# GPSIMD start-up fills given waits on their own semaphore, in a software-pipelined pre-norm attention and spline-FFN kernel

A Trainium2 kernel in raw Bass, reviewed for correctness before it was run.

## The reference

~~~python
import numpy as np
import jax
import jax.numpy as jnp
def _softmax(x, axis=-1):
    return jax.nn.softmax(x, axis=axis)
def _gelu(x):
    return jax.nn.gelu(x, approximate=True)
def _silu(x):
    return jax.nn.silu(x)
def _sigmoid(x):
    return jax.nn.sigmoid(x)
def _layernorm(x, axis=-1, eps=1e-05):
    m = jnp.mean(x, axis=axis, keepdims=True)
    v = jnp.var(x, axis=axis, keepdims=True)
    return (x - m) / jnp.sqrt(v + eps)
def _scatter_add(tgt, idx, src, axis=0):
    return tgt.at[idx].add(src)
def _segment_sum(src, seg, n):
    return jax.ops.segment_sum(src, seg, n)
kernel_name = 'mk_seq_preln_d1_jaxref_r8_788ef5'
def setup_inputs(seed: int=0):
    np.random.seed(seed)
    _w = jnp.asarray
    def _L0_attn_setup():
        import jax, jax.numpy as jnp
        import numpy as np
        DIM = 256
        N_HEADS = 16
        HEAD_DIM = DIM // N_HEADS
        WINDOW = 32
        B, S = (2, 256)
        key = jax.random.key(seed)
        kx, kq, kk, kv, ko = jax.random.split(key, 5)
        bound = 1.0 / np.sqrt(DIM)
        x = jax.random.normal(kx, (B, S, DIM), dtype=jnp.float32)
        wq = jax.random.uniform(kq, (DIM, DIM), jnp.float32, -bound, bound)
        wk = jax.random.uniform(kk, (DIM, DIM), jnp.float32, -bound, bound)
        wv = jax.random.uniform(kv, (DIM, DIM), jnp.float32, -bound, bound)
        wo = jax.random.uniform(ko, (DIM, DIM), jnp.float32, -bound, bound)
        return {'x': x, 'wq': wq, 'wk': wk, 'wv': wv, 'wo': wo}
    _L0_attn_in = _L0_attn_setup()
    def _L0_ffn_setup():
        import jax, jax.numpy as jnp
        import numpy as np
        HIDDEN = 256
        INTER = 1024
        COMPRESSION = 128.9
        def _n_ctrl(out_size, in_size):
            return max(16, int(out_size * in_size / COMPRESSION))
        def _catmull_rom_grid(n_ctrl, n_samples):
            t = np.linspace(0.0, n_ctrl - 1.0, n_samples, dtype=np.float64)
            i = np.clip(np.floor(t).astype(np.int64), 0, n_ctrl - 2)
            f = (t - i).astype(np.float32)
            idx = np.stack([np.clip(i + k, 0, n_ctrl - 1) for k in (-1, 0, 1, 2)], axis=0)
            return (jnp.asarray(idx.astype(np.int32)), jnp.asarray(f))
        def spline_reconstruct(control_points, out_size, in_size):
            n = out_size * in_size
            idx, f = _catmull_rom_grid(control_points.shape[0], n)
            p0, p1, p2, p3 = (control_points[idx[0]], control_points[idx[1]], control_points[idx[2]], control_points[idx[3]])
            f2 = f * f
            f3 = f2 * f
            w = 0.5 * (2.0 * p1 + (p2 - p0) * f + (2.0 * p0 - 5.0 * p1 + 4.0 * p2 - p3) * f2 + (3.0 * p1 - p0 - 3.0 * p2 + p3) * f3)
            return w.reshape(out_size, in_size)
        key = jax.random.key(seed)
        k0, k1, k2, k3 = jax.random.split(key, 4)
        hidden_states = jax.random.normal(k0, (4, 256, HIDDEN), dtype=jnp.float32)
        gate_cp = jax.random.normal(k1, (_n_ctrl(INTER, HIDDEN),), dtype=jnp.float32) * 0.02
        up_cp = jax.random.normal(k2, (_n_ctrl(INTER, HIDDEN),), dtype=jnp.float32) * 0.02
        down_cp = jax.random.normal(k3, (_n_ctrl(HIDDEN, INTER),), dtype=jnp.float32) * 0.02
        return {'hidden_states': hidden_states, 'gate_cp': gate_cp, 'up_cp': up_cp, 'down_cp': down_cp}
    _L0_ffn_in = _L0_ffn_setup()
    _d = {'L0_attn_x': _L0_attn_in['x'], 'L0_attn_wq': _L0_attn_in['wq'], 'L0_attn_wk': _L0_attn_in['wk'], 'L0_attn_wv': _L0_attn_in['wv'], 'L0_attn_wo': _L0_attn_in['wo'], 'L0_ffn_gate_cp': _L0_ffn_in['gate_cp'], 'L0_ffn_up_cp': _L0_ffn_in['up_cp'], 'L0_ffn_down_cp': _L0_ffn_in['down_cp']}
    _x0 = _d['L0_attn_x']
    _d['L0_attn_x'] = jax.random.normal(jax.random.fold_in(jax.random.key(seed), 1), (16, 256, 256), dtype=_x0.dtype)
    del _x0
    return _d
def reference(L0_attn_x, L0_attn_wq, L0_attn_wk, L0_attn_wv, L0_attn_wo, L0_ffn_gate_cp, L0_ffn_up_cp, L0_ffn_down_cp):
    def _L0_attn_ref(x, wq, wk, wv, wo):
        import jax, jax.numpy as jnp
        import numpy as np
        DIM = 256
        N_HEADS = 16
        HEAD_DIM = DIM // N_HEADS
        WINDOW = 32
        B, S = (2, 256)
        b, s, d = x.shape
        scale = HEAD_DIM ** (-0.5)
        q = (x @ wq.T).reshape(b, s, N_HEADS, HEAD_DIM)
        k = (x @ wk.T).reshape(b, s, N_HEADS, HEAD_DIM)
        v = (x @ wv.T).reshape(b, s, N_HEADS, HEAD_DIM)
        scores = jnp.einsum('bihd,bjhd->bhij', q, k) * scale
        idx = jnp.arange(s)
        mask = idx[None, :] - idx[:, None] > WINDOW // 2
        scores = jnp.where(mask[None, None, :, :], -jnp.inf, scores)
        attn = jax.nn.softmax(scores, axis=-1)
        out = jnp.einsum('bhij,bjhd->bihd', attn, v).reshape(b, s, d)
        return out @ wo.T
    def _L0_ffn_ref(hidden_states, gate_cp, up_cp, down_cp):
        import jax, jax.numpy as jnp
        import numpy as np
        HIDDEN = 256
        INTER = 1024
        COMPRESSION = 128.9
        def _n_ctrl(out_size, in_size):
            return max(16, int(out_size * in_size / COMPRESSION))
        def _catmull_rom_grid(n_ctrl, n_samples):
            t = np.linspace(0.0, n_ctrl - 1.0, n_samples, dtype=np.float64)
            i = np.clip(np.floor(t).astype(np.int64), 0, n_ctrl - 2)
            f = (t - i).astype(np.float32)
            idx = np.stack([np.clip(i + k, 0, n_ctrl - 1) for k in (-1, 0, 1, 2)], axis=0)
            return (jnp.asarray(idx.astype(np.int32)), jnp.asarray(f))
        def spline_reconstruct(control_points, out_size, in_size):
            n = out_size * in_size
            idx, f = _catmull_rom_grid(control_points.shape[0], n)
            p0, p1, p2, p3 = (control_points[idx[0]], control_points[idx[1]], control_points[idx[2]], control_points[idx[3]])
            f2 = f * f
            f3 = f2 * f
            w = 0.5 * (2.0 * p1 + (p2 - p0) * f + (2.0 * p0 - 5.0 * p1 + 4.0 * p2 - p3) * f2 + (3.0 * p1 - p0 - 3.0 * p2 + p3) * f3)
            return w.reshape(out_size, in_size)
        gate_w = spline_reconstruct(gate_cp, INTER, HIDDEN)
        up_w = spline_reconstruct(up_cp, INTER, HIDDEN)
        down_w = spline_reconstruct(down_cp, HIDDEN, INTER)
        gate = jnp.einsum('bsh,ih->bsi', hidden_states, gate_w)
        up = jnp.einsum('bsh,ih->bsi', hidden_states, up_w)
        inter = jax.nn.silu(gate) * up
        return jnp.einsum('bsi,hi->bsh', inter, down_w)
    x = L0_attn_x
    x = x + _L0_attn_ref(_layernorm(x, axis=-1), L0_attn_wq, L0_attn_wk, L0_attn_wv, L0_attn_wo)
    x = x + _L0_ffn_ref(_layernorm(x, axis=-1), L0_ffn_gate_cp, L0_ffn_up_cp, L0_ffn_down_cp)
    return x
_drawn_inputs = setup_inputs
def setup_inputs(seed=0):
    import zlib
    import numpy as np
    out = dict(_drawn_inputs(seed))
    spreads = {}
    factors = {'L0_attn_wq': 4.059, 'L0_attn_wk': 3.93, 'L0_ffn_up_cp': 3.12, 'L0_ffn_down_cp': 3.291}
    for name, (base, spread) in spreads.items():
        noise = np.random.default_rng([zlib.crc32(name.encode()), seed]).standard_normal(out[name].shape)
        drawn = base * np.exp(spread * noise) if base else spread * noise
        out[name] = jnp.asarray(drawn.astype(out[name].dtype))
    for name, factor in factors.items():
        out[name] = (out[name] * factor).astype(out[name].dtype)
    return out
~~~

## The kernel before

This version failed with a data race:

~~~text
RaceCondition: Serialization hazard (Pool instruction with Q7 core 2 writing SBUF partitions 32-47 then Pool instruction with Q7 core 0 writing SBUF partitions 32-47): the earlier instruction is Pool instruction #5 and engine Pool is only synchronized with Pool instructions through #4 when the current instruction issues; two Q7 cores both reading, or both writing, the same 16 SBUF partitions at the same time can corrupt data and hang the Pool engine (seen on trn2 hardware). Make the Pool engine wait for the earlier instruction's completion before it issues the current one.
Earlier instruction:
I-443 :  PL Memset out=[dt.float32@HALF_set:[[2, 128], [1, 2]]] mode=Const constant=3204448256  update:S[filled]++1
Current instruction:
I-444 :  PL Memset out=[dt.float32@KS_set+131072:[[4096, 32], [1, 4096]]] mode=Const constant=1065353216  update:S[filled]++1
~~~

~~~python
from contextlib import ExitStack
import numpy as np
import concourse.bass as bass
from concourse import mybir
F32 = mybir.dt.float32
F32R = mybir.dt.float32r
BF16 = mybir.dt.bfloat16
ALU = mybir.AluOpType
ACT = mybir.ActivationFunctionType
AX = mybir.AxisListType
B, S, D = 16, 256, 256
H, DH = 16, 16
INTER = 1024
WINDOW = 32
AHEAD = WINDOW // 2
EPS = 1e-5
SCALE = DH ** -0.5
NEG = -1e30
SEQS = 2
T = SEQS * S
TURNS = B // SEQS
TT = T // 128
KB = D // 128
IB = INTER // 128
NP = H // 2
NG = H // 4
J1 = 128 - AHEAD
W1 = S - J1
W0 = 128 + AHEAD
SW = S + W1
STACK = 64
MROW = 3 * DH
DMA = 16
COMPRESSION = 128.9
NW = INTER * D
NC = max(16, int(NW / COMPRESSION))
NQ = NW // 128
TAPS, POWERS = 5, 4
CHUNKS = 3 * NQ // 512
def spline_grid():
    step = (NC - 1.0) / (NW - 1.0)
    first = np.clip(np.floor(np.arange(NQ) * 128 * step).astype(np.int64), 0, NC - 2)
    psi = np.arange(NQ) * 128 * step - first - 1.0
    return step, first, psi
STEP, FIRST, PSI = spline_grid()
COLUMNS = (np.arange(NQ).reshape(INTER, KB).T.reshape(-1), np.arange(NQ).reshape(D, IB).T.reshape(-1))
COLUMNS = (COLUMNS[0], COLUMNS[0], COLUMNS[1])
def spline_tables():
    p = np.arange(128) * STEP
    smooth = 0.5 * np.array([[0, 0, 2, 0, 0], [0, -1, 0, 1, 0], [-1, 4, -5, 2, 0], [-1, 3, -3, 1, 0]], np.float64)
    jump = 0.5 * np.array([[1, -2, 0, 2, -1], [1, -4, 6, -4, 1]], np.float64)
    binomial = ((1, 0, 0, 0), (1, 1, 0, 0), (1, 2, 1, 0), (1, 3, 3, 1))
    rows = np.zeros((3, 32, 2, 128), np.float64)
    for r in range(TAPS):
        for j in range(POWERS):
            for part, table in ((0, jump), (1, smooth)):
                for k in range(j, len(table)):
                    rows[:, r * POWERS + j, part] += table[k, r] * binomial[k][j] * p ** (k - j)
    rows[2] *= 0.5
    powers = np.zeros((3, 32, NQ), np.float64)
    for m in range(3):
        for j in range(POWERS):
            powers[m, j:TAPS * POWERS:POWERS] = PSI[COLUMNS[m]] ** j
    over = np.maximum(PSI[None, :] + p[:, None], 0.0) ** 2
    return (rows.reshape(96, -1).astype(np.float32), powers.reshape(96, -1).astype(np.float32),
            over.astype(np.float32))
PERIOD = 62.0
def steps_of_turn():
    out = [("x", 0, -59), ("la", 0, -55), ("la", 1, -53.5), ("lb", 0, -53), ("lb", 1, -52),
           ("zt", 0, -50), ("zt", 1, -48.5), ("ld", 0, -31), ("mt", 0, -5.5), ("ld", 1, -2.5), ("v", 0, 2),
           ("v", 1, 3.5), ("xr", 0, 8), ("xr", 1, 20), ("mt", 1, 25.5)]
    out += [("qk", i, -45 + 3 * i) for i in range(4)]
    for s in range(SEQS):
        out += [("s1", s * NP + p, 31 * s - 26 + 2.6 * p) for p in range(NP)]
        out += [("sc", s * NP + p, 31 * s + 3.9 * p) for p in range(NP)]
        out += [("ot", 2 * s, 31 * s + 34), ("ot", 2 * s + 1, 31 * s + 35.2), ("on", s, 31 * s + 38),
                ("wo", s, 31 * s + 41), ("ma", s, 31 * s + 43.5), ("mb", s, 31 * s + 45.5)]
    out += [("av", g, 7.8 * g + 8.1) for g in range(2 * NG)]
    out += [("z2", 0, 77.5), ("z2", 1, 80)]
    out += [("ga", ib, 83 + 3.7 * ib) for ib in range(IB)]
    out += [("up", ib, 84.85 + 3.7 * ib) for ib in range(IB)]
    out += [("ic", ib, 86.4 + 3.7 * ib) for ib in range(IB)]
    out += [("dn", i, 116 + 2.9 * i) for i in range(2 * TT)]
    out += [("y", 0, 128.5), ("y", 1, 140)]
    return out
def all_steps():
    out = [(t * PERIOD + at, what, t, n) for t in range(TURNS) for what, n, at in steps_of_turn()]
    out += [(-70, "raw", 0, 0), (-51, "split", 0, 0), (-47, "tap", 0, 0)]
    out += [((-33, -30.5, -28)[u] if u < 3 else -27 + 6.5 * (u - 2), "ws", 0, u) for u in range(CHUNKS)]
    return [i[1:] for i in sorted(out, key=lambda i: i[0])]
STEPS = all_steps()
def count_steps():
    seen, out = {}, {}
    for what, t, n in STEPS:
        seen[what] = seen.get(what, 0) + 1
        out[what, t, n] = seen[what]
    return out
COUNT = count_steps()
def nth(what, t, n):
    return COUNT[what, t, n] if t >= 0 else 0
RING = ("zt", "qk", "v", "mt", "av", "ot", "on", "wo", "z2", "ga", "up", "dn")
PAIRS = ("s1", "sc", "ws")
def opens_bank(what, n):
    return what in RING and not (what == "dn" and n % 4)
RING_USES = [i for i in STEPS if opens_bank(i[0], i[2])]
PAIR_USES = [i for i in STEPS if i[0] in PAIRS]
PLACE = {i: k for uses in (RING_USES, PAIR_USES) for k, i in enumerate(uses)}
def build(nc, x, wqk, wv, wo, points, powers, rows, over, ident, identb, upper, out):
    ctx = ExitStack()
    with ctx:
        def sb(name, shape, dt=F32):
            return ctx.enter_context(nc.sbuf_tensor(name, shape, dt))
        def sem(name):
            return ctx.enter_context(nc.semaphore(name))
        ID = sb("ID", [128, 128])
        IDB = sb("IDB", [128, 128], BF16)
        UP = sb("UP", [128, 256], BF16)
        WQKh = sb("WQKh", [128, KB, 2 * D], F32R)
        WQKl = sb("WQKl", [128, KB, 2 * D], F32R)
        WV = sb("WV", [128, KB, 2 * D], F32R)
        WO = sb("WO", [128, KB, 2 * D], F32R)
        WGUh = sb("WGUh", [128, 2, KB, INTER], F32R)
        WGUl = sb("WGUl", [128, 2, KB, INTER], F32R)
        WD = sb("WD", [128, IB, 2 * D], F32R)
        X = sb("X", [128, TT, D])
        X1 = [sb(f"X1{i}", [128, TT, D]) for i in range(2)]
        Z = sb("Z", [128, TT, D])
        ST, MV, VE, RSTD = ([sb(f"{n}{i}", [128, TT] + w) for i in range(2)]
                            for n, w in (("ST", [6]), ("MV", [2]), ("VE", []), ("RSTD", [])))
        HALF = sb("HALF", [128, SEQS])
        ZT = sb("ZT", [128, 2, KB, T], F32R)
        YT = sb("YT", [128, 2, KB, T], F32R)
        OTT = sb("OTT", [128, 2, KB, S], F32R)
        QM = sb("QM", [128, SEQS, NP, S], F32R)
        KS = sb("KS", [128, SEQS, NP, S], F32R)
        QKS = [sb(f"QKS{i}", [128, 2, T], F32R) for i in range(3)]
        V = sb("V", [128, TT, H, 2, DH])
        M = sb("M", [128, SEQS, 2, H])
        P = sb("P", [128, 2, 4, SW])
        OT = sb("OT", [128, NG, S])
        R = sb("R", [128, H])
        MT = sb("MT", [H, S], F32R)
        STAGED = [q[:, :, :] for q in QKS] + [
            X[:, :, :].rearrange("p j d -> p (j d)").rearrange("p (a t) -> p a t", a=2).bitcast(F32R)]
        RAW = P[:, :, :, :].rearrange("p a b c -> p (a b c)")
        with ExitStack() as early:
            TAP = early.enter_context(nc.sbuf_tensor("TAP", [96, NQ], F32))
            POWER = early.enter_context(nc.sbuf_tensor("POWER", [96, NQ], F32))
            OVER = early.enter_context(nc.sbuf_tensor("OVER", [128, NQ], F32))
            W = early.enter_context(nc.sbuf_tensor("W", [128, 4, 512], F32))
            ROWS = early.enter_context(nc.sbuf_tensor("ROWS", [96, 2, 128], F32))
        IN = sb("IN", [128, IB, 2, T], F32R)
        GU = sb("GU", [128, 2, T])
        ring = [ctx.enter_context(nc.psum_tensor(f"ring{i}", [128, 512], F32)) for i in range(4)]
        pairs = [ctx.enter_context(nc.psum_tensor(f"pair{i}", [128, 2, 512], F32)) for i in range(2)]
        const_loaded, raw_loaded, points_loaded, x_loaded = map(sem, (
            "const_loaded", "raw_loaded", "points_loaded", "x_loaded"))
        qk_loaded, m_loaded = ([sem(f"{n}{s}") for s in range(SEQS)] for n in ("qk_loaded", "m_loaded"))
        xr_loaded, y_stored = ([[sem(f"{n}{i}{s}") for s in range(SEQS)] for i in range(2)]
                               for n in ("xr_loaded", "y_stored"))
        filled, raw_high, raw_low, tapped, ws_over, ws_sum, ws_high, ws_low = map(sem, (
            "filled", "raw_high", "raw_low", "tapped", "ws_over", "ws_sum", "ws_high", "ws_low"))
        zt_made, qk_made, v_made, s1_made, mt_made, sc_made, av_made, ot_made, on_made, wo_made, z2_made = map(sem, (
            "zt_made", "qk_made", "v_made", "s1_made", "mt_made", "sc_made", "av_made", "ot_made", "on_made",
            "wo_made", "z2_made"))
        ga_made, up_made, dn_made, ws_made = map(sem, ("ga_made", "up_made", "dn_made", "ws_made"))
        zt_high, qk_high, v_done, exp_done, av_done, on_high, z2_high, tanh_done, in_high = map(sem, (
            "zt_high", "qk_high", "v_done", "exp_done", "av_done", "on_high", "z2_high", "tanh_done", "in_high"))
        zt_low, qk_low, max_done, mt_done, recip_done, ot_done, on_low, wo_done, z2_low, ga_done, up_done, y_done = map(
            sem, ("zt_low", "qk_low", "max_done", "mt_done", "recip_done", "ot_done", "on_low", "wo_done", "z2_low",
                  "ga_done", "up_done", "y_done"))
        stats_done, mean_done, var_done, rstd_done, norm_done = ([sem(f"{n}{i}") for i in range(2)] for n in (
            "stats_done", "mean_done", "var_done", "rstd_done", "norm_done"))
        sel_done, in_low = map(sem, ("sel_done", "in_low"))
        N_QK, N_M = 12 * DMA, 2 * DMA
        def emptied(step):
            what, t, n = step
            if what == "dn":
                return y_done, nth("y", t, n // 4)
            done = {"zt": zt_low, "qk": qk_low, "v": v_done, "mt": mt_done, "av": av_done, "ot": ot_done, "on": on_low,
                    "wo": wo_done, "z2": z2_low, "ga": ga_done, "up": up_done, "s1": max_done, "sc": exp_done,
                    "ws": ws_sum}[what]
            return done, nth(*step)
        def bank(what, t, n):
            return ring[PLACE[what, t, n - n % 4 if what == "dn" else n] % 4]
        def pair(what, t, n):
            return pairs[PLACE[what, t, n] % 2]
        def halves(bk):
            return bk[:].rearrange("p (k t) -> p k t", k=2)
        def seq(buf, part, s):
            return buf[:, part, :, s * S:(s + 1) * S]
        def raw(i, n):
            return RAW[:, i * KB * D:(i + n) * KB * D].rearrange("p (k c) -> p k c", k=KB)
        def spline_part(u, part):
            m, j = divmod(u, 4)
            if m < 2:
                return (WGUh, WGUl)[part][:, m, j // 2, j % 2 * 512:(j % 2 + 1) * 512]
            return WD[:, 2 * j:2 * j + 2, part * D:(part + 1) * D]
        def spline_over(u):
            m, j = divmod(u, 4)
            if m < 2:
                return OVER[:].rearrange("p (o k) -> p k o", k=KB)[:, j // 2, j % 2 * 512:(j % 2 + 1) * 512]
            return OVER[:].rearrange("p (h i) -> p i h", i=IB)[:, 2 * j:2 * j + 2, :]
        def shaped(ap, u):
            return ap if u < 8 else ap.rearrange("p (a n) -> p a n", a=2)
        block = ctx.enter_context(nc.Block())
        @block.sync
        def _(sp):
            def tokens(dram, t, s, n):
                a = t * T + s * S
                return dram[a:a + n, :].rearrange("(j p) d -> p j d", p=128)
            for what, t, n in STEPS:
                if what == "raw":
                    sp.dma_start(X[:], tokens(x, 0, 0, T)).then_inc(x_loaded, DMA)
                    sp.dma_start(ID[:], ident).then_inc(const_loaded, DMA)
                    sp.dma_start(raw(0, 2), wqk.rearrange("(k p) c -> p k c", p=128)).then_inc(raw_loaded, DMA)
                    sp.dma_start(raw(2, 1), wv.rearrange("(k p) c -> p k c", p=128)).then_inc(raw_loaded, DMA)
                    sp.dma_start(raw(3, 1), wo.rearrange("(k p) c -> p k c", p=128)).then_inc(raw_loaded, DMA)
                    for dst, src in ((IDB, identb), (UP, upper)):
                        sp.dma_start(dst[:], src).then_inc(const_loaded, DMA)
                    for dst, src in ((TAP, points), (POWER, powers), (OVER, over)):
                        sp.dma_start(dst[:], src).then_inc(points_loaded, DMA)
                    sp.dma_start(ROWS[:], rows.rearrange("r (a p) -> r a p", a=2)).then_inc(points_loaded, DMA)
                elif what == "x" and t:
                    if t:
                        sp.wait_ge(zt_made, nth("zt", t - 1, 1))
                    if t:
                        sp.wait_ge(qk_loaded[0], N_QK * t)
                    if t:
                        sp.wait_ge(qk_loaded[1], N_QK * t)
                    sp.dma_start(X[:], tokens(x, t, 0, T)).then_inc(x_loaded, DMA)
                elif what == "ld":
                    sp.wait_ge(filled, 4)
                    if t:
                        sp.wait_ge(sc_made, nth("sc", t - 1, n * NP + NP - 1))
                    sp.wait_ge(qk_low, nth("qk", t, 3))
                    for i in range(4):
                        w, a = divmod(i, 2)
                        hi, lo = (STAGED[i][:, part, n * S:(n + 1) * S].bitcast(F32) for part in range(2))
                        dst, parts = ((QM, (hi, lo, hi)), (KS, (hi, hi, lo)))[w]
                        for k, src in enumerate(parts):
                            r = STACK * a + DH * k
                            sp.dma_start(dst[r:r + DH, n, :, :].bitcast(F32), src).then_inc(qk_loaded[n], DMA)
                elif what == "mt":
                    sp.wait_ge(mt_done, nth("mt", t, n))
                    for a in range(2):
                        r = STACK * a + MROW
                        sp.dma_start(QM[r:r + 1, n, :, :].bitcast(F32),
                                     MT[a * NP:(a + 1) * NP, :].bitcast(F32)).then_inc(m_loaded[n], DMA)
                elif what == "xr":
                    if t >= 2:
                        sp.wait_ge(y_stored[t % 2][n], DMA * (t // 2))
                    sp.dma_start(X1[t % 2][:, 2 * n:2 * n + 2, :], tokens(x, t, n, S)).then_inc(xr_loaded[t % 2][n], DMA)
                elif what == "y":
                    sp.wait_ge(y_done, nth("y", t, n))
                    sp.dma_start(tokens(out, t, n, S), X1[t % 2][:, 2 * n:2 * n + 2, :]).then_inc(y_stored[t % 2][n], DMA)
            for i in range(2):
                for s in range(SEQS):
                    sp.wait_ge(y_stored[i][s], DMA * TURNS // 2)
        @block.gpsimd
        def _(pool):
            nc.gpsimd.memset(HALF[:], -0.5).then_inc(filled, 1)
            nc.gpsimd.memset(KS[32:64, :, :, :].bitcast(F32), 1.0).then_inc(filled, 1)
            nc.gpsimd.memset(KS[96:128, :, :, :].bitcast(F32), 1.0).then_inc(filled, 1)
            nc.gpsimd.memset(V[:, :, :, 1, :], 1.0).then_inc(filled, 1)
            for what, t, n in STEPS:
                if what in ("la", "ma"):
                    i = 0 if what == "la" else 1
                    j = slice(2 * n, 2 * n + 2)
                    pool.wait_ge(filled, 1)
                    pool.wait_ge(var_done[i], nth(what, t, n))
                    nc.gpsimd.tensor_tensor(RSTD[i][:, j], VE[i][:, j], HALF[:], ALU.pow).then_inc(rstd_done[i], 1)
                elif what == "ws":
                    pool.wait_ge(ws_high, n + 1)
                    nc.gpsimd.tensor_tensor(spline_part(n, 1), shaped(W[:, n % 4, :], n), spline_part(n, 0).bitcast(F32),
                                            ALU.subtract).then_inc(ws_low, 1)
                elif what == "sc" and n % 2:
                    k = n // 2 % 2
                    pool.wait_ge(exp_done, nth("sc", t, n))
                    nc.gpsimd.affine_select(out=P[:, k, :, 0:J1], in_=P[:, k, :, 0:J1], pattern=[[0, 4], [1, J1]],
                                            compare_op=ALU.is_ge, fill=0.0, base=AHEAD,
                                            channel_multiplier=-1).then_inc(sel_done, 1)
                    nc.gpsimd.affine_select(out=P[:, k, :, S:S + 128], in_=P[:, k, :, S:S + 128],
                                            pattern=[[0, 4], [1, 128]], compare_op=ALU.is_ge, fill=0.0,
                                            base=J1 + AHEAD - 128, channel_multiplier=-1).then_inc(sel_done, 1)
                elif what == "ic":
                    pool.wait_ge(in_high, nth("ic", t, n))
                    nc.gpsimd.tensor_tensor(IN[:, n, 1, :], GU[:, n % 2, :], IN[:, n, 0, :].bitcast(F32),
                                            ALU.subtract).then_inc(in_low, 1)
        @block.scalar
        def _(act):
            copy = lambda dst, src: nc.scalar.activation(dst, src, ACT.Copy)
            for what, t, n in STEPS:
                if what == "split":
                    act.wait_ge(raw_loaded, 3 * DMA)
                    copy(WQKh[:], raw(0, 2)).then_inc(raw_high, 1)
                    copy(WV[:, :, 0:D], raw(2, 1)).then_inc(raw_high, 1)
                    copy(WO[:, :, 0:D], raw(3, 1)).then_inc(raw_high, 1)
                elif what == "ws":
                    act.wait_ge(ws_sum, n + 1)
                    copy(spline_part(n, 0), shaped(W[:, n % 4, :], n)).then_inc(ws_high, 1)
                elif what == "zt":
                    act.wait_ge(zt_made, nth("zt", t, n))
                    if t:
                        act.wait_ge(v_made, nth("v", t - 1, 1))
                    copy(seq(ZT, 0, n), halves(bank(what, t, n))).then_inc(zt_high, 1)
                elif what == "qk":
                    act.wait_ge(qk_made, nth("qk", t, n))
                    if t:
                        act.wait_ge(qk_loaded[0], N_QK * t)
                    if t:
                        act.wait_ge(qk_loaded[1], N_QK * t)
                    copy(STAGED[n][:, 0, :], bank(what, t, n)[:]).then_inc(qk_high, 1)
                elif what == "v":
                    act.wait_ge(filled, 4)
                    act.wait_ge(v_made, nth("v", t, n))
                    if t:
                        act.wait_ge(av_made, nth("av", t - 1, 2 * NG - 1))
                    for j in range(2):
                        i = copy(V[:, 2 * n + j, :, 0, :],
                                 bank(what, t, n)[:, j * D:(j + 1) * D].rearrange("p (h c) -> p h c", c=DH))
                    i.then_inc(v_done, 1)
                elif what == "sc":
                    g = n // 2
                    act.wait_ge(sc_made, nth("sc", t, n))
                    if n % 2 == 0 and (g >= 2 or t):
                        act.wait_ge(av_made, nth("av", t, g - 2) if g >= 2 else nth("av", t - 1, 2 * NG - 2 + g))
                    if t == 0 and n == 0:
                        act.wait_ge(raw_low, 3)
                    nc.scalar.activation(P[:, g % 2, 2 * (n % 2):2 * (n % 2) + 2, :], pair(what, t, n)[:, :, 0:SW],
                                         ACT.Exp, scale=SCALE).then_inc(exp_done, 1)
                elif what == "av":
                    act.wait_ge(av_made, nth("av", t, n))
                    if n == 0:
                        if t:
                            act.wait_ge(ot_made, nth("ot", t - 1, 3))
                    elif n == NG:
                        act.wait_ge(ot_made, nth("ot", t, 1))
                    copy(OT[:, n % NG, :], bank(what, t, n)[:, 0:S]).then_inc(av_done, 1)
                elif what == "on":
                    act.wait_ge(on_made, nth("on", t, n))
                    if t + n:
                        act.wait_ge(wo_made, nth("wo", t, 0) if n else nth("wo", t - 1, 1))
                    copy(OTT[:, 0, :, :], halves(bank(what, t, n))).then_inc(on_high, 1)
                elif what == "z2":
                    act.wait_ge(z2_made, nth("z2", t, n))
                    if t:
                        act.wait_ge(up_made, nth("up", t - 1, IB - 1))
                    copy(seq(YT, 0, n), halves(bank(what, t, n))).then_inc(z2_high, 1)
                elif what == "ga":
                    act.wait_ge(ga_made, nth("ga", t, n))
                    if t or n >= 2:
                        act.wait_ge(in_low, nth("ic", t, n - 2) if n >= 2 else nth("ic", t - 1, IB - 2 + n))
                    nc.scalar.activation(GU[:, n % 2, :], bank(what, t, n)[:], ACT.Tanh, scale=0.5).then_inc(tanh_done, 1)
                elif what == "ic":
                    act.wait_ge(up_done, nth("up", t, n))
                    if t:
                        act.wait_ge(dn_made, nth("dn", t - 1, 2 * TT - 1))
                    copy(IN[:, n, 0, :], GU[:, n % 2, :]).then_inc(in_high, 1)
        @block.vector
        def _(dve):
            tt = nc.vector.tensor_tensor
            ts = nc.vector.tensor_scalar
            stt = nc.vector.scalar_tensor_tensor
            def low(dst, src, high):
                return tt(dst, src, high.bitcast(F32), ALU.subtract)
            for what, t, n in STEPS:
                if what == "split":
                    dve.wait_ge(raw_high, 3)
                    low(WQKl[:], raw(0, 2), WQKh[:]).then_inc(raw_low, 1)
                    low(WV[:, :, D:2 * D], raw(2, 1), WV[:, :, 0:D]).then_inc(raw_low, 1)
                    low(WO[:, :, D:2 * D], raw(3, 1), WO[:, :, 0:D]).then_inc(raw_low, 1)
                elif what == "tap":
                    dve.wait_ge(points_loaded, 4 * DMA)
                    tt(TAP[:], TAP[:], POWER[:], ALU.mult).then_inc(tapped, 1)
                elif what == "ws":
                    dve.wait_ge(ws_made, n + 1)
                    if n >= 4:
                        dve.wait_ge(ws_low, n - 3)
                    w, pr = shaped(W[:, n % 4, :], n), pair(what, t, n)
                    tt(w, shaped(pr[:, 0, :], n), spline_over(n), ALU.mult).then_inc(ws_over, 1)
                    dve.wait_ge(ws_over, n + 1)
                    tt(w, w, shaped(pr[:, 1, :], n), ALU.add).then_inc(ws_sum, 1)
                elif what in ("la", "ma"):
                    i, src = (0, X) if what == "la" else (1, X1[t % 2])
                    if what == "la":
                        dve.wait_ge(x_loaded, DMA * (t + 1))
                    else:
                        dve.wait_ge(wo_done, nth("wo", t, n))
                    js = (2 * n, 2 * n + 1)
                    for j in js:
                        last = nc.vector.bn_stats(ST[i][:, j, :], src[:, j, :])
                    last.then_inc(stats_done[i], 1)
                    dve.wait_ge(stats_done[i], nth(what, t, n))
                    for j in js:
                        last = nc.vector.bn_aggr(MV[i][:, j, :], ST[i][:, j, :])
                    last.then_inc(mean_done[i], 1)
                    dve.wait_ge(mean_done[i], nth(what, t, n))
                    ts(VE[i][:, js[0]:js[0] + 2], MV[i][:, js[0]:js[0] + 2, 1], EPS, None, ALU.add).then_inc(var_done[i], 1)
                elif what in ("lb", "mb"):
                    i, src, dst = (0, X, X) if what == "lb" else (1, X1[t % 2], Z)
                    dve.wait_ge(rstd_done[i], nth({"lb": "la", "mb": "ma"}[what], t, n))
                    for j in (2 * n, 2 * n + 1):
                        last = ts(dst[:, j, :], src[:, j, :], MV[i][:, j, 0:1], RSTD[i][:, j:j + 1], ALU.subtract, ALU.mult)
                    last.then_inc(norm_done[i], 1)
                elif what == "zt":
                    dve.wait_ge(zt_high, nth("zt", t, n))
                    low(seq(ZT, 1, n), halves(bank(what, t, n)), seq(ZT, 0, n)).then_inc(zt_low, 1)
                elif what == "qk":
                    dve.wait_ge(qk_high, nth("qk", t, n))
                    low(STAGED[n][:, 1, :], bank(what, t, n)[:], STAGED[n][:, 0, :]).then_inc(qk_low, 1)
                elif what == "s1":
                    s, p = divmod(n, NP)
                    dve.wait_ge(s1_made, nth("s1", t, n))
                    if p == 0:
                        if t:
                            dve.wait_ge(mt_made, nth("mt", t - 1, s))
                    for it, cols in ((0, slice(0, W0)), (1, slice(W0, W0 + S))):
                        i = nc.vector.tensor_reduce(out=M[:, s, it, :].rearrange("p (a k) -> p a k", a=2)[:, :, p],
                                                    in_=pair(what, t, n)[:, :, cols], axis=AX.X, op=ALU.max, negate=True)
                    i.then_inc(max_done, 1)
                elif what == "mt":
                    dve.wait_ge(mt_made, nth("mt", t, n))
                    if t + n:
                        dve.wait_ge(m_loaded[1 - n], N_M * (t + n))
                    nc.vector.tensor_copy(MT[:], bank(what, t, n)[0:H, 0:S]).then_inc(mt_done, 1)
                elif what == "ot":
                    dve.wait_ge(ot_made, nth("ot", t, n))
                    if t:
                        dve.wait_ge(z2_made, nth("z2", t - 1, n // 2))
                    heads = bank(what, t, n)[:].rearrange("p (h c) -> p h c", c=2 * DH)
                    nc.vector.reciprocal(R[:], heads[:, :, DH]).then_inc(recip_done, 1)
                    dve.wait_ge(recip_done, nth("ot", t, n))
                    tt(Z[:, n, :].rearrange("p (h c) -> p h c", c=DH), heads[:, :, 0:DH],
                       R[:].unsqueeze(2).broadcast_to([128, H, DH]), ALU.mult).then_inc(ot_done, 1)
                elif what == "on":
                    dve.wait_ge(on_high, nth("on", t, n))
                    low(OTT[:, 1, :, :], halves(bank(what, t, n)), OTT[:, 0, :, :]).then_inc(on_low, 1)
                elif what == "wo":
                    dve.wait_ge(xr_loaded[t % 2][n], DMA * (t // 2 + 1))
                    dve.wait_ge(wo_made, nth("wo", t, n))
                    x1 = X1[t % 2][:, 2 * n:2 * n + 2, :]
                    tt(x1, x1, halves(bank(what, t, n)), ALU.add).then_inc(wo_done, 1)
                elif what == "z2":
                    dve.wait_ge(z2_high, nth("z2", t, n))
                    low(seq(YT, 1, n), halves(bank(what, t, n)), seq(YT, 0, n)).then_inc(z2_low, 1)
                elif what == "ga":
                    gu = GU[:, n % 2, :]
                    dve.wait_ge(tanh_done, nth("ga", t, n))
                    stt(out=gu, in0=gu, scalar=1.0, in1=bank(what, t, n)[:], op0=ALU.add, op1=ALU.mult).then_inc(ga_done, 1)
                elif what == "up":
                    gu = GU[:, n % 2, :]
                    dve.wait_ge(up_made, nth("up", t, n))
                    dve.wait_ge(ga_done, nth("ga", t, n))
                    tt(gu, gu, bank(what, t, n)[:], ALU.mult).then_inc(up_done, 1)
                elif what == "y":
                    dve.wait_ge(dn_made, nth("dn", t, 4 * n + 3))
                    x1 = X1[t % 2][:, 2 * n:2 * n + 2, :]
                    tt(x1, x1, halves(bank("dn", t, 4 * n)), ALU.add).then_inc(y_done, 1)
        @block.tensor
        def _(pe):
            mm = nc.tensor.matmul
            turn_to = nc.tensor.transpose
            def turn_rows(bk, src, s, done):
                for k in range(KB):
                    for it in range(2):
                        i = turn_to(bk[:, k * S + it * 128:k * S + (it + 1) * 128],
                                    src[:, 2 * s + it, k * 128:(k + 1) * 128], ID[:])
                i.then_inc(done, 1)
            def columns(b, wh, wl, act, done):
                for kb in range(KB):
                    mm(b[:], wh[:, kb], act[:, 0, kb, :], start=kb == 0, stop=False)
                    mm(b[:], wh[:, kb], act[:, 1, kb, :], start=False, stop=False)
                    i = mm(b[:], wl[:, kb], act[:, 0, kb, :], start=False, stop=kb == KB - 1)
                i.then_inc(done, 1)
            def rows_of(b, first, blocks, act, w):
                for k in blocks:
                    mm(b, act(k, 0), w[:, k, 0:D], start=first and k == 0, stop=False, skip_group_check=True)
                    mm(b, act(k, 0), w[:, k, D:2 * D], start=False, stop=False, skip_group_check=True)
                    i = mm(b, act(k, 1), w[:, k, 0:D], start=False, stop=False, skip_group_check=True)
                return i
            for what, t, n in STEPS:
                if what in PAIRS and PLACE[what, t, n] >= 2:
                    pe.wait_ge(*emptied(PAIR_USES[PLACE[what, t, n] - 2]))
                elif opens_bank(what, n) and PLACE[what, t, n] >= 4:
                    pe.wait_ge(*emptied(RING_USES[PLACE[what, t, n] - 4]))
                if what in RING:
                    bk = bank(what, t, n)
                if what == "raw":
                    pe.wait_ge(const_loaded, 3 * DMA)
                elif what == "ws":
                    pe.wait_ge(tapped, 1)
                    m, j = divmod(n, 4)
                    for part in range(2):
                        i = mm(pair(what, t, n)[:, part, :], ROWS[32 * m:32 * m + 32, part, :],
                               TAP[32 * m:32 * m + 32, j * 512:(j + 1) * 512], start=True, stop=True)
                    i.then_inc(ws_made, 1)
                elif what == "zt":
                    pe.wait_ge(norm_done[0], nth("lb", t, n))
                    turn_rows(bk, X, n, zt_made)
                elif what == "qk":
                    pe.wait_ge(raw_low, 3)
                    pe.wait_ge(zt_low, nth("zt", t, 1))
                    cols = slice(n * 128, (n + 1) * 128)
                    columns(bk, WQKh[:, :, cols], WQKl[:, :, cols], ZT, qk_made)
                elif what == "v":
                    pe.wait_ge(zt_low, nth("zt", t, 1))
                    for j in range(2):
                        i = rows_of(bk[:, j * D:(j + 1) * D], j == 0, range(KB),
                                    lambda k, part: ZT[:, part, k, (2 * n + j) * 128:(2 * n + j + 1) * 128], WV)
                    i.then_inc(v_made, 1)
                elif what == "s1":
                    s, p = divmod(n, NP)
                    if p == 0:
                        pe.wait_ge(qk_loaded[s], N_QK * (t + 1))
                    pr = pair(what, t, n)
                    for it, c, w in ((0, 0, W0), (1, W0, S)):
                        for a in range(2):
                            r = slice(STACK * a, STACK * a + MROW)
                            mm(pr[:, a, c:c + w], QM[r, s, p, it * 128:(it + 1) * 128], KS[r, s, p, 0:w],
                               start=it == 0, stop=False, skip_group_check=True)
                    for a in range(2):
                        i = mm(pr[:, a, AHEAD:AHEAD + 384].rearrange("p (i j) -> p i j", j=128)[:, 0:3:2, :],
                               IDB[:], UP[:].rearrange("p (i j) -> p i j", i=2), start=False, stop=True,
                               skip_group_check=True)
                    i.then_inc(s1_made, 1)
                elif what == "mt":
                    pe.wait_ge(max_done, nth("s1", t, n * NP + NP - 1))
                    for it in range(2):
                        i = turn_to(bk[0:H, it * 128:(it + 1) * 128], M[:, n, it, :], ID[:])
                    i.then_inc(mt_made, 1)
                elif what == "sc":
                    s, p = divmod(n, NP)
                    if p == 0:
                        pe.wait_ge(m_loaded[s], N_M * (t + 1))
                    pr = pair(what, t, n)
                    for jt, c, w in ((0, 0, S), (1, S, W1)):
                        for a in range(2):
                            r = slice(STACK * a, STACK * a + MROW + 1)
                            i = mm(pr[:, a, c:c + w], KS[r, s, p, jt * 128:(jt + 1) * 128], QM[r, s, p, S - w:S],
                                   start=jt == 0, stop=jt == 1, skip_group_check=True)
                    i.then_inc(sc_made, 1)
                elif what == "av":
                    pe.wait_ge(v_done, nth("v", t, 1))
                    pe.wait_ge(sel_done, nth("sc", t, 2 * n + 1) // 2 * 2)
                    for jt, c, w in ((0, 0, S), (1, S, W1)):
                        for hl in range(4):
                            i = mm(bk[32 * hl:32 * hl + 32, S - w:S],
                                   V[:, n // NG * 2 + jt, n % NG * 4 + hl, :, :].rearrange("p a c -> p (a c)"),
                                   P[:, n % 2, hl, c:c + w], start=jt == 0, stop=jt == 1)
                    i.then_inc(av_made, 1)
                elif what == "ot":
                    pe.wait_ge(av_done, nth("av", t, n // 2 * NG + NG - 1))
                    for g in range(NG):
                        i = turn_to(bk[:, g * 128:(g + 1) * 128], OT[:, g, n % 2 * 128:(n % 2 + 1) * 128], ID[:])
                    i.then_inc(ot_made, 1)
                elif what == "on":
                    pe.wait_ge(ot_done, nth("ot", t, 2 * n + 1))
                    turn_rows(bk, Z, n, on_made)
                elif what == "wo":
                    pe.wait_ge(on_low, nth("on", t, n))
                    for j in range(2):
                        i = rows_of(bk[:, j * D:(j + 1) * D], j == 0, range(KB),
                                    lambda k, part: OTT[:, part, k, j * 128:(j + 1) * 128], WO)
                    i.then_inc(wo_made, 1)
                elif what == "z2":
                    pe.wait_ge(norm_done[1], nth("mb", t, n))
                    turn_rows(bk, Z, n, z2_made)
                elif what in ("ga", "up"):
                    pe.wait_ge(ws_low, 8)
                    pe.wait_ge(z2_low, nth("z2", t, 1))
                    inner = slice(n * 128, (n + 1) * 128)
                    m = ("ga", "up").index(what)
                    columns(bk, WGUh[:, m, :, inner], WGUl[:, m, :, inner], YT, (ga_made, up_made)[m])
                elif what == "dn":
                    pe.wait_ge(ws_low, CHUNKS)
                    pe.wait_ge(in_low, nth("ic", t, IB - 1))
                    j, part = divmod(n, 2)
                    i = rows_of(bk[:, j % 2 * D:(j % 2 + 1) * D], j % 2 == 0,
                                range(part * IB // 2, (part + 1) * IB // 2),
                                lambda k, hl: IN[:, k, hl, j * 128:(j + 1) * 128], WD)
                    i.then_inc(dn_made, 1)
def kernel(L0_attn_x, L0_attn_wq, L0_attn_wk, L0_attn_wv, L0_attn_wo, L0_ffn_gate_cp, L0_ffn_up_cp,
           L0_ffn_down_cp):
    import ml_dtypes
    import concourse.bacc as bacc
    from concourse.bass_utils import run_bass_kernel_spmd
    def windows(cp, columns):
        cp = np.asarray(cp)
        at = np.clip(FIRST[columns][None, :] + np.arange(-1, TAPS - 1)[:, None], 0, NC - 1)
        rows = np.zeros((32, NQ), np.float32)
        rows[:TAPS * POWERS] = np.repeat(cp[at], POWERS, axis=0)
        return rows
    def by_head(w):
        return np.asarray(w).reshape(NP, 2, DH, D).transpose(3, 1, 2, 0).reshape(D, D)
    rows, powers, over = spline_tables()
    upper = np.triu(np.ones((128, 128)), 1) * NEG
    arrays = {
        "x": np.asarray(L0_attn_x).reshape(B * S, D),
        "wqk": np.concatenate([by_head(L0_attn_wq), by_head(L0_attn_wk)], axis=1),
        "wv": np.asarray(L0_attn_wv).T,
        "wo": np.asarray(L0_attn_wo).T,
        "points": np.concatenate([windows(c, q) for c, q in zip((L0_ffn_gate_cp, L0_ffn_up_cp, L0_ffn_down_cp), COLUMNS)]),
        "powers": powers,
        "rows": rows,
        "over": over,
        "ident": np.eye(128, dtype=np.float32),
        "identb": np.eye(128, dtype=ml_dtypes.bfloat16),
        "upper": np.concatenate([upper, np.zeros((128, AHEAD)), upper[:, :J1]], axis=1).astype(ml_dtypes.bfloat16),
    }
    arrays = {k: np.ascontiguousarray(v) for k, v in arrays.items()}
    nc = bacc.Bacc("TRN2", target_bir_lowering=False, num_devices=1)
    args = [nc.dram_tensor(k, v.shape, mybir.dt.from_np(v.dtype), kind="ExternalInput").ap()
            for k, v in arrays.items()]
    out = nc.dram_tensor("out", (B * S, D), F32, kind="ExternalOutput").ap()
    build(nc, *args, out)
    r = run_bass_kernel_spmd(nc, [arrays], core_ids=[0])
    return r.results[0]["out"].reshape(B, S, D)
~~~

## The change

The change orders the four GPSIMD fills (`HALF`, two partition bands of `KS`, and the ones half of `V`) by waiting on `filled` after each one. Two Q7 cores then never write the same 16 partitions at once. The last wait also covers every later GPSIMD reader of `HALF`, so the per-step `pool.wait_ge(filled, 1)` is dropped. The rest of the kernel is unchanged: eight turns of two sequences, each engine walking one sorted timetable, with four rotating PSUM banks and two bank pairs.

~~~diff
--- before.py
+++ after.py
@@ -259,16 +259,19 @@
                     sp.wait_ge(y_stored[i][s], DMA * TURNS // 2)
         @block.gpsimd
         def _(pool):
             nc.gpsimd.memset(HALF[:], -0.5).then_inc(filled, 1)
+            pool.wait_ge(filled, 1)
             nc.gpsimd.memset(KS[32:64, :, :, :].bitcast(F32), 1.0).then_inc(filled, 1)
+            pool.wait_ge(filled, 2)
             nc.gpsimd.memset(KS[96:128, :, :, :].bitcast(F32), 1.0).then_inc(filled, 1)
+            pool.wait_ge(filled, 3)
             nc.gpsimd.memset(V[:, :, :, 1, :], 1.0).then_inc(filled, 1)
+            pool.wait_ge(filled, 4)
             for what, t, n in STEPS:
                 if what in ("la", "ma"):
                     i = 0 if what == "la" else 1
                     j = slice(2 * n, 2 * n + 2)
-                    pool.wait_ge(filled, 1)
                     pool.wait_ge(var_done[i], nth(what, t, n))
                     nc.gpsimd.tensor_tensor(RSTD[i][:, j], VE[i][:, j], HALF[:], ALU.pow).then_inc(rstd_done[i], 1)
                 elif what == "ws":
                     pool.wait_ge(ws_high, n + 1)
~~~

## The check

The check is the build for the chip, then a run in the instruction-level simulator with its race detector on. The run must end, and the outputs must be finite and agree with the reference within bounds. The ways it can end:

A. it passes
B. a data race: two accesses to the same memory (SBUF, PSUM or DRAM) that nothing orders, a PSUM bank conflict among them
C. a semaphore race: a wait that different increments can meet, or an increment or clear that is not ordered with a wait and can change what the wait sees
D. deadlock or hang: instructions wait on each other for ever, whether the build finds the cycle, the simulator stops, or the run times out
E. NaN or inf turns up in an output or on the way
F. wrong values: finite, but they differ from the reference by more than the check allows
G. a read of memory that was never written or still holds another tile's data, or an access out of bounds
H. the build refuses the kernel: no space, an operand or instruction that the hardware rules do not allow, or a check of the builder such as low-precision accumulation
I. the chip stops the program with an error

## The review, before the run

**Changed code.** The fill on `KS[32:64]` starts at partition 32, so its Q7 core 0 meets the partitions that core 2 serves in the `HALF` fill. Each fill now waits for the one before it (`filled` 1, 2, 3, then 4). Only GPSIMD increments `filled`, four times in all, and SP and ACT wait for 4. Every later GPSIMD operand starts at partition 0 and spans 128, so each core keeps its own partitions. The reported hazard is closed.

**SBUF reuse, checked safe.**
- `X`: `x` waits for `zt_made` and both `qk_loaded` before reloading.
- `ZT`: ACT waits for `v_made` of the last turn, and DVE follows through `zt_high`.
- `P`: exp waits for `av_made` two groups back, and for `raw_low` on first use.
- `KS`/`QM`: `ld` waits for `filled` 4 and for `sc_made` of the last turn.
- `MT`: guarded by `m_loaded[1 - n]`.
- `IN`/`GU` over the early `TAP`, `POWER`, `OVER`, `W`, `ROWS`: late GPSIMD reads of `W` precede later `sel_done` and `rstd_done` increments, which PE and DVE wait on before ACT reaches `ic`.
- DVE read-after-write: `stats_done`, `mean_done`, `ws_over`, `recip_done`, `wo_done` and `ga_done` are all waited on.

**DMA counts, checked.** `qk_loaded` gets 12×16 per turn, `m_loaded` 2×16, `points_loaded` 4×16, and `y_stored` ends at 64.

**Layouts and numerics, checked.** Head order, the mask offsets (16 and 0) and the accumulation starts agree. The masked exponent stays far below overflow at these weight scales.

**PSUM ring: least trust.** A ring use at place k waits for use k-4 to be emptied: `pe.wait_ge(*emptied(RING_USES[PLACE[what, t, n] - 4]))`. Most kinds are emptied within their own step. `dn` is different: its bank opens at n%4 == 0, is filled over four steps, and is released only by a later `y` step (`return y_done, nth("y", t, n // 4)`).

Absolute times with PERIOD 62, starting from turn 0's first down-projection:

| time | ring use | place |
|---|---|---|
| 116 | dn(0,0) | k |
| 116.9 | av(1,6) | k+1 |
| 118.5 | mt(2,0) | k+2 |
| 124.7 | av(1,7) | k+3 |
| 126 | v(2,0) | k+4 |
| 127 | ot(1,2) | k+5 |
| 127.5 | v(2,1) | k+6 |
| 127.6 | dn(0,4) | k+7 |
| 128.2 | ot(1,3) | k+8 |
| 131 | on(1,1) | k+9 |
| 132.1 | av(2,0) | k+10 |
| 134 | wo(1,1) | k+11 |

At v(2,0) PE waits for `y_done` ≥ 1, which y(0,0) gives at 128.5. `dn(0,3)` at 124.7 has already been issued, so its data is not the obstacle.

DVE walks the same list, and before y(0,0) it must pass ot(1,2) at 127. There it waits on `dve.wait_ge(ot_made, nth("ot", t, n))`. PE issues ot(1,2) only after v(2,0). The cycle is PE v(2,0) → DVE y(0,0) → DVE ot(1,2) → PE ot(1,2) → PE v(2,0). No other engine increments `y_done`.

A second block lies behind it inside PE alone. wo(1,1) at 134 is four uses after dn(0,4), so it waits for `y_done` ≥ 2. y(0,1) needs `dn_made` from dn(0,7), which PE holds at 136.3, after wo(1,1). Moving `y` ahead of `ot` would therefore not be enough.

Nothing earlier holds a ring bank past its own step, so start-up, turn 0's attention and most of turn 1 should run. The pair banks are emptied in the step that fills them and form no such cycle. The old failure came at the second fill, so that run showed nothing about this part of the timetable.

**What could come first.** A race in the part of the first two turns that runs would be reported before the stall, but none was found. The operands are unchanged and the version before already built and reached the simulator, so a refusal is unlikely.

Chances: A 5%, B 5%, C 1%, D 84%, E 1%, F 2%, G 1%, H 1%, I 0%.

Forecast: D

## The result

The version failed with a data race.

~~~text
RaceCondition: Single-core race (core 0)
WRITE(R) without proper synchronization with prior op READ(R) which is DVE instruction #104, but this WRITE is only synchronized with DVE instructions through #103.
Prior Instruction I-2250 : DVE TensorTensor wait:S[recip_done]>=1 out=[dt.float32@Z_set:[[1024, 128], [1, 256]]] in=[dt.float32@ring0_set:[[512, 128], [32, 16], [1, 16]], dt.float32@R_set:[[16, 128], [1, 16], [0, 16]]] op=AluOpType.mult  update:S[ot_done]++1
Current Instruction I-2252 : DVE Reciprocal wait:S[ot_made]>=2 out=[dt.float32@R_set:[[16, 128], [1, 16]]] in=[dt.float32@ring1_set+16:[[512, 128], [32, 16]]]  update:S[recip_done]++1
~~~

## The repair

A later version passed the same check. Against the failing version:

~~~diff
--- before.py
+++ after.py
@@ -100,11 +100,20 @@
     return COUNT[what, t, n] if t >= 0 else 0
 RING = ("zt", "qk", "v", "mt", "av", "ot", "on", "wo", "z2", "ga", "up", "dn")
 PAIRS = ("s1", "sc", "ws")
-def opens_bank(what, n):
-    return what in RING and not (what == "dn" and n % 4)
-RING_USES = [i for i in STEPS if opens_bank(i[0], i[2])]
-PAIR_USES = [i for i in STEPS if i[0] in PAIRS]
-PLACE = {i: k for uses in (RING_USES, PAIR_USES) for k, i in enumerate(uses)}
+def places(kinds, banks):
+    at = {i: k for k, i in enumerate(STEPS)}
+    free, had, bank, before = [-1] * banks, [None] * banks, {}, {}
+    for k, (what, t, n) in enumerate(STEPS):
+        if what in kinds and not (what == "dn" and n % 4):
+            b = min(range(banks), key=lambda i: free[i])
+            assert free[b] < k, (what, t, n)
+            bank[what, t, n], before[what, t, n] = b, had[b]
+            had[b] = what, t, n
+            free[b] = at["y", t, n // 4] if what == "dn" else k
+    return bank, before
+RING_BANK, RING_BEFORE = places(RING, 4)
+PAIR_BANK, PAIR_BEFORE = places(PAIRS, 2)
+BEFORE = {**RING_BEFORE, **PAIR_BEFORE}
 def build(nc, x, wqk, wv, wo, points, powers, rows, over, ident, identb, upper, out):
     ctx = ExitStack()
     with ctx:
@@ -138,7 +147,7 @@
         M = sb("M", [128, SEQS, 2, H])
         P = sb("P", [128, 2, 4, SW])
         OT = sb("OT", [128, NG, S])
-        R = sb("R", [128, H])
+        R = sb("R", [128, TT, H])
         MT = sb("MT", [H, S], F32R)
         STAGED = [q[:, :, :] for q in QKS] + [
             X[:, :, :].rearrange("p j d -> p (j d)").rearrange("p (a t) -> p a t", a=2).bitcast(F32R)]
@@ -182,9 +191,9 @@
                     "ws": ws_sum}[what]
             return done, nth(*step)
         def bank(what, t, n):
-            return ring[PLACE[what, t, n - n % 4 if what == "dn" else n] % 4]
+            return ring[RING_BANK[what, t, n - n % 4 if what == "dn" else n]]
         def pair(what, t, n):
-            return pairs[PLACE[what, t, n] % 2]
+            return pairs[PAIR_BANK[what, t, n]]
         def halves(bk):
             return bk[:].rearrange("p (k t) -> p k t", k=2)
         def seq(buf, part, s):
@@ -432,10 +441,10 @@
                     if t:
                         dve.wait_ge(z2_made, nth("z2", t - 1, n // 2))
                     heads = bank(what, t, n)[:].rearrange("p (h c) -> p h c", c=2 * DH)
-                    nc.vector.reciprocal(R[:], heads[:, :, DH]).then_inc(recip_done, 1)
+                    nc.vector.reciprocal(R[:, n, :], heads[:, :, DH]).then_inc(recip_done, 1)
                     dve.wait_ge(recip_done, nth("ot", t, n))
                     tt(Z[:, n, :].rearrange("p (h c) -> p h c", c=DH), heads[:, :, 0:DH],
-                       R[:].unsqueeze(2).broadcast_to([128, H, DH]), ALU.mult).then_inc(ot_done, 1)
+                       R[:, n, :].unsqueeze(2).broadcast_to([128, H, DH]), ALU.mult).then_inc(ot_done, 1)
                 elif what == "on":
                     dve.wait_ge(on_high, nth("on", t, n))
                     low(OTT[:, 1, :, :], halves(bank(what, t, n)), OTT[:, 0, :, :]).then_inc(on_low, 1)
@@ -483,10 +492,8 @@
                     i = mm(b, act(k, 1), w[:, k, 0:D], start=False, stop=False, skip_group_check=True)
                 return i
             for what, t, n in STEPS:
-                if what in PAIRS and PLACE[what, t, n] >= 2:
-                    pe.wait_ge(*emptied(PAIR_USES[PLACE[what, t, n] - 2]))
-                elif opens_bank(what, n) and PLACE[what, t, n] >= 4:
-                    pe.wait_ge(*emptied(RING_USES[PLACE[what, t, n] - 4]))
+                if BEFORE.get((what, t, n)):
+                    pe.wait_ge(*emptied(BEFORE[what, t, n]))
                 if what in RING:
                     bk = bank(what, t, n)
                 if what == "raw":
~~~

## Which parts matter

Each of these was run through the same check:

- only the part of the repair at lines 141 to 141 (from `R = sb("R", [128, H])`) of the failing version: was refused by the build ("AssertionError: reciprocal free size mismatch: AP[0] has 64 elements per partition, AP[1] has 16 elements per partition /   line 619, in kernel: build(nc, *args, out) /   line 363, in build: @block.vector")
- only the part of the repair at lines 435 to 438 (from `nc.vector.reciprocal(R[:], heads[:, :, DH]).then_inc(recip_done, 1)`) of the failing version: was refused by the build ("IndexError: too many indices for AP: access pattern is 2-dimensional, but 3 were indexed /   line 619, in kernel: build(nc, *args, out) /   line 363, in build: @block.vector")
- the repair without its part at lines 141 to 141 (from `R = sb("R", [128, H])`) of the failing version: was refused by the build ("IndexError: too many indices for AP: access pattern is 2-dimensional, but 3 were indexed /   line 626, in kernel: build(nc, *args, out) /   line 372, in build: @block.vector")
- the repair without its part at lines 435 to 438 (from `nc.vector.reciprocal(R[:], heads[:, :, DH]).then_inc(recip_done, 1)`) of the failing version: was refused by the build ("AssertionError: reciprocal free size mismatch: AP[0] has 64 elements per partition, AP[1] has 16 elements per partition /   line 626, in kernel: build(nc, *args, out) /   line 372, in build: @block.vector")

## Why

**The fault.** `R = sb("R", [128, H])` is one buffer shared by all `ot` steps. In each `ot` step DVE does three things in order:

- It fills the buffer with `nc.vector.reciprocal(R[:], heads[:, :, DH]).then_inc(recip_done, 1)`.
- It waits on `recip_done`.
- It reads the buffer in the `tt(Z[:, n, :]...)` multiply, which increments `ot_done`.

The next `ot` step overwrites `R`. DVE never waits on `ot_done` anywhere; only PE does, in its `on` step and, through `emptied`, before it reuses a bank that an `ot` step held.

**The message.** `wait:S[recip_done]>=1` marks the multiply of the first `ot` step, ot(0,0) at time 34. `wait:S[ot_made]>=2` marks the reciprocal of the second, ot(0,1) at 35.2. No other DVE step is timed between 34 and 35.2.

The last thing DVE knows about its own past is `recip_done` ≥ 1, which covers the first reciprocal. That agrees with "synchronized with DVE instructions through #103". The multiply is #104.

`ot_made` ≥ 2 adds nothing. PE's ot(0,1) waits for `av_done` and for an older bank use, not for `ot_done`. The write to `R` is therefore unordered with the earlier read: a write-after-read on one engine.

These lines are the same in the version before. That run stopped at the GPSIMD fills, and this run reports no Pool hazard.

**What removes it.** Two places do: `R = sb("R", [128, TT, H])`, and the reciprocal and multiply on `R[:, n, :]`. `TT` is 4 and `n` runs 0 to 3, so each `ot` step of a turn has its own slice.

A slice comes back only in the next turn, and by then an order exists. PE's `on` waits for `ot_done` of the pair, and DVE's `on` waits for `on_high`, which follows `on_made`. DVE thus learns that the multiplies finished. This cures the race and does not merely quiet the checker.

The partial runs show only that these two places belong together. Each alone is refused over shape or index, and so is the repair without either.

By the same reasoning, `dve.wait_ge(ot_done, nth("ot", t, n) - 1)` before the reciprocal would also order the two accesses, as would two slices indexed by `n % 2`. Neither was run.

**What has nothing to do with it.** `places`, `RING_BANK`, `PAIR_BANK`, `BEFORE` and the changed PE wait do not touch `R`. They replace strict rotation of the banks with an allocator that keeps a `dn` bank busy until its `y` step.

That answers a separate stall which the code predicts for the failing version:

- On PE, v(2,0) at 126 comes before ot(1,2) at 127. On DVE, ot(1,2) comes before y(0,0) at 128.5.
- PE at v(2,0) waits for `y_done`.
- DVE, at ot(1,2), waits for the `ot_made` that PE has yet to reach.

**Not settled.** No run takes the `R` lines without the bank lines, or the bank lines alone. So the stall itself was never seen, and whether the `R` lines alone would pass is not run. The listing suggests they would not.

## On a chip

The evidence does not settle whether a chip would be harmed. The Trainium skill's page "VectorE: DVE Perf Modes" measures stale data for a same-engine read-after-write without a semaphore, but reports no write-after-read. By that page's model the second reciprocal is not held back, since both operations start at partition 0, so overlap is not excluded; no run shows wrong values.

## The review in hindsight

The review forecast D and gave B 5%. The gap stands beside the line "DVE read-after-write: `stats_done`, `mean_done`, `ws_over`, `recip_done`, `wo_done` and `ga_done` are all waited on." That line is true as far as it goes, but it checks one direction only. `recip_done` orders the multiply after its own reciprocal; it says nothing about the next reciprocal overwriting `R` after that multiply.

`R` is also missing from the list of reused buffers, and the line "none was found" about races in the first two turns rested on that incomplete list. The review nowhere asks what orders DVE's overwriting of a buffer that DVE has just read.

Two facts in the code would have shown the fault: `R` has no index for `n`, and `ot_done` is waited on by PE alone. With ot(0,0) at 34 and ot(0,1) at 35.2 adjacent on DVE, no wait that covers the read lies between it and the overwrite.

The ring analysis holds as read from the code, and the repair rewrites exactly that allocation, but the predicted stall lies about 90 time units later. The review said itself that an early race would be reported first.

## What to carry to other kernels

In hand-synchronised code, list every buffer that is written more than once, scratch buffers without a loop index first, and check both directions: the reader waits for the writer, and the next writer waits for the last reader, even when both run on one engine. A semaphore that its own engine never waits on gives that engine no order unless another engine carries it back. After a fix at start-up, review all later code as untested, and place each suspected fault on the timetable, because the first one that the run reaches decides the report.
